# A change to a kernel

A Trainium2 kernel in raw Bass. Each change is traced through the code before it is run; then its result is given, and at the end why.

## The inputs

From the reference program:

~~~python
kernel_name = 'mk_xattn_seq_d1_seqx_r2_d9de99'
~~~

The reference program's inputs, by name, type and shape:

~~~text
x: float32 [16, 512, 1024]
ctx_2048: float32 [16, 512, 1024]
L0_xattn_theta_w: float32 [256, 512]
L0_xattn_theta_b: float32 [256]
L0_xattn_phi_w: float32 [256, 512]
L0_xattn_phi_b: float32 [256]
L0_xattn_g_w: float32 [256, 512]
L0_xattn_g_b: float32 [256]
L0_xattn_w_w: float32 [512, 256]
L0_xattn_w_b: float32 [512]
L0_xattn_bn_gamma: float32 [512]
L0_xattn_bn_beta: float32 [512]
L0_xattn_bn_mean: float32 [512]
L0_xattn_bn_var: float32 [512]
~~~

## The kernel

This version passes the check below. Parts that the changes do not touch are left out, as marked.

~~~python
from contextlib import ExitStack
import concourse.bass as bass
from concourse import mybir
F32 = mybir.dt.float32
F32R = mybir.dt.float32r
BF16 = mybir.dt.bfloat16
ALU = mybir.AluOpType
ACT = mybir.ActivationFunctionType
P = 128
EPS = 1e-5
def xattn_kernel(nc, x, ctx_in, theta_w, theta_b, phi_w, phi_b, g_w, g_b, w_w, w_b,
                 bn_gamma, bn_beta, bn_mean, bn_var, out):
    B, C, N = x.shape
    CI = theta_w.shape[0]
    KC = C // P
    KI = CI // P
    HALF = 512
    NH = N // HALF
    CH = N // P
    QT = 4
    QN = N // QT
    NK = C // 32
    RING = 4
    assert CH * 32 == QN and NH * HALF == N
    HELD = [(0, 0), (0, 1), (0, 2), (1, 1), (1, 2), (1, 3), (2, 2), (2, 3), (3, 0), (3, 3)]
    UPPER = len(HELD) * P
    BANK_SPAN = [(0, 3 * P), (3 * P, 6 * P), (6 * P, UPPER)]
    LOWER = [(3, 2), (0, 3), (1, 0), (2, 1), (3, 1), (2, 0)]
    TURNED_EARLY = [(0, 0, 0), (1, 1, 0), (2, 2, 0), (3, 1, 1), (4, 2, 1), (6, 2, 2), (8, 0, 3)]
    TURNED_LATE = [(5, 3, 1), (7, 3, 2), (9, 3, 3)]
    LAST_OF_BANK = (2, 5, 9)
    PLAIN = [(0, 3, 0), (3, 6, 5), (6, 9, 10), (9, 10, 15)]
    T_BANK = [0, 1, 2, 0]
# ... lines 34 to 40 stand in the diff
        def sb(name, shape, dt=F32):
            return ctx.enter_context(nc.sbuf_tensor(name, shape, dt))
        def sem(name):
            return ctx.enter_context(nc.semaphore(name))
        x_sb = [sb(f"x_sb{p}", [P, KC, N]) for p in range(2)]
        ctx_sb = sb("ctx_sb", [P, NK, QN])
        ctxT = sb("ctxT", [P, RING, C])
        ctxT_hi = sb("ctxT_hi", [P, CH, C], F32R)
        ctxT_lo = sb("ctxT_lo", [P, CH, C], F32R)
        x_hi = sb("x_hi", [P, KC, N], F32R)
        x_lo = sb("x_lo", [P, KC, N], F32R)
        th_hi = sb("th_hi", [P, KI, N], F32R)
        th_lo = sb("th_lo", [P, KI, N], F32R)
# ... lines 54 to 61 left out
        wt_hi = sb("wt_hi", [P, KC, CI], F32R)
        wt_lo = sb("wt_lo", [P, KC, CI], F32R)
        wp_hi = sb("wp_hi", [P, KC, CI], F32R)
        wp_lo = sb("wp_lo", [P, KC, CI], F32R)
        z_hi = sb("z_hi", [P, KC, C], F32R)
        z_lo = sb("z_lo", [P, KC, C], F32R)
        phi_nat = sb("phi_nat", [P, KI, C])
        zb_row = sb("zb_row", [P, C])
        bp_row = sb("bp_row", [P, CI])
        ctx_sum = sb("ctx_sum", [P, C])
        sum_hi = sb("sum_hi", [P, C], F32R)
        sum_lo = sb("sum_lo", [P, C], F32R)
        ident = sb("ident", [P, P])
        ident_r = sb("ident_r", [P, P], F32R)
        ones_r = sb("ones_r", [P, P], F32R)
        junk = sb("junk", [P, KI, C], BF16)
        s_col = sb("s_col", [P, KC])
        p1_raw = sb("p1_raw", [P, KI])
        p1 = sb("p1", [P, KI])
        vec_rows = sb("vec_rows", [5 * KC + 3 * KI, P])
        vec_cols = sb("vec_cols", [P, 5 * KC + 3 * KI])
        bt_col, bp_col, bg_col = (vec_cols[:, 5 * KC + i * KI:5 * KC + (i + 1) * KI] for i in range(3))
        nbp_col = sb("nbp_col", [P, KI])
        tmp = sb("tmp", [P, 8, KC])
        const = sb("const", [P, KC])
        scale = sb("scale", [P, KC])
        m_flat = mt[:, :, :].rearrange("p a b -> p (a b)")
        t_hi = mt[:, 0:2, :].rearrange("p a (b c) -> p (a b) c", b=2)
# ... lines 90 to 103 stand in the diff
        in_w1, in_w2, in_w3, in_vec, in_bp = (sem(n) for n in ("in_w1", "in_w2", "in_w3", "in_vec", "in_bp"))
        in_w4 = sem("in_w4")
        in_ctx = sem("in_ctx")
        in_x = [sem(f"in_x{p}") for p in range(2)]
        stored = sem("stored")
        ident_done, ones_done, ident_r_made = sem("ident_done"), sem("ones_done"), sem("ident_r_made")
        vec_step = sem("vec_step")
        vec_turned = sem("vec_turned")
        root_done = sem("root_done")
# ... lines 113 to 118 stand in the diff
        ctxT_used = sem("ctxT_used")
        sum_split = sem("sum_split")
        x_hi_made, x_lo_made = sem("x_hi_made"), sem("x_lo_made")
        gram_chunk = sem("gram_chunk")
        gram_row = sem("gram_row")
        m_done, m_made = sem("m_done"), sem("m_made")
        gram_f32 = sem("gram_f32")
        gram_hi_made, gram_lo_made = sem("gram_hi_made"), sem("gram_lo_made")
        low_done, low_hi_made, low_lo_made = (sem(n) for n in ("low_done", "low_hi_made", "low_lo_made"))
        s_done, s_made, s_taken = (sem(n) for n in ("s_done", "s_made", "s_taken"))
# ... lines 129 to 135 stand in the diff
            return ap.bitcast(F32)
        def held(tile, j, i):
            at = HELD.index((j, i)) * P
            return tile[:, at:at + P]
        def gram_block(up, low, j, i):
            return held(up, j, i) if (j, i) in HELD else low[:, LOWER.index((j, i)), :]
        def gram_bank(place):
# ... lines 143 to 151 stand in the diff
            body(B - 1, B // 2 - 1, 1, False, False)
# ... lines 153 to 187 stand in the diff
                    load_x(b + 2, par)
            batches(sp, body)
            sp.wait_ge(stored, 16 * KC * B)
        @block.gpsimd
        def _(pool):
            nc.gpsimd.memset(ident[:, :], 0.0).then_inc(ident_done, 1)
            pool.wait_ge(ident_done, 1)
# ... lines 195 to 228 stand in the diff
                    prep_x(b + 1, 1 - par)
            batches(pool, body)
        @block.scalar
        def _(act):
            def hi(dst, src, sem_):
                nc.scalar.activation(dst, src, ACT.Copy).then_inc(sem_, 1)
            def ctx_hi(b, c):
                act.wait_ge(ctxT_made, CH * b + (c + 1))
                hi(ctxT_hi[:, c, :], ctxT[:, c % RING, :], ctxT_hi_made)
            def prep_x(b, half, par):
# ... lines 239 to 269 stand in the diff
                    hi(gram_hi[:, a:z], stage[:, a:z], gram_hi_made)
                next_hi(2)
                for g in range(2):
                    act.wait_ge(low_done, 2 * b + (g + 1))
                    hi(low_hi[:, 3 * g:3 * g + 3, :],
                       LOW_BANK[g][:, 0:3 * P].rearrange("p (j c) -> p j c", j=3), low_hi_made)
                def theta(m):
                    for h in range(NH):
                        act.wait_ge(th_done, NT * b + (NH * m + h + 1))
                        nc.scalar.activation(th_hi[:, m, h * HALF:(h + 1) * HALF], TH_BANK[m][h][:, :],
                                             ACT.Identity, bias=bt_col[:, m:m + 1]).then_inc(th_hi_made, 1)
                next_hi(3)
                theta(0)
                next_hi(4)
                next_hi(5)
                for r, m in enumerate(T_ORDER):
                    act.wait_ge(t_taken, KC * b + (r + 1))
                    hi(t_hi[:, m, :], stage[:, r * CI:(r + 1) * CI], t_hi_made)
                next_hi(6)
                next_hi(7)
                for k in range(KI):
                    act.wait_ge(q_taken, KI * b + (k + 1))
                    hi(q_hi[:, k, :], stage[:, k * C:(k + 1) * C], q_hi_made)
                theta(1)
                if nxt:
                    prep_x(b + 1, half + (1 if par else 0), 1 - par)
            batches(act, body)
        @block.vector
        def _(dve):
            steps = [0]
            def chain(ins):
# ... lines 301 to 365 stand in the diff
                        dve.wait_ge(gram_row, 3 * b + (i + 1))
                    at = a * P - BANK_SPAN[g][0]
                    ins = nc.vector.tensor_tensor(stage[:, a * P:z * P], gbank[g][:, at:at + (z - a) * P],
                                                  f(m_flat[:, m * P:(m + z - a) * P]), ALU.add)
                    if i != 2:
                        ins.then_inc(gram_f32, 1)
                for i, (a, z) in enumerate(BANK_SPAN):
                    dve.wait_ge(gram_hi_made, 3 * b + (i + 1))
                    nc.vector.tensor_tensor(gram_lo[:, a:z], stage[:, a:z], f(gram_hi[:, a:z]),
                                            ALU.subtract).then_inc(gram_lo_made, 1)
                for g in range(2):
                    dve.wait_ge(low_hi_made, 2 * b + (g + 1))
                    nc.vector.tensor_tensor(low_lo[:, 3 * g:3 * g + 3, :],
                                            LOW_BANK[g][:, 0:3 * P].rearrange("p (j c) -> p j c", j=3),
                                            f(low_hi[:, 3 * g:3 * g + 3, :]),
                                            ALU.subtract).then_inc(low_lo_made, 1)
                def theta(m):
                    for h in range(NH):
                        dve.wait_ge(th_hi_made, NT * b + (NH * m + h + 1))
                        cols = slice(h * HALF, (h + 1) * HALF)
# ... lines 386 to 399 stand in the diff
                    dve.wait_ge(t_hi_made, KC * b + (r + 1))
                    nc.vector.tensor_tensor(t_lo[:, m, :], stage[:, r * CI:(r + 1) * CI], f(t_hi[:, m, :]),
                                            ALU.subtract).then_inc(t_lo_made, 1)
                for r, m in enumerate(T_ORDER):
                    dve.wait_ge(t_done, KC * b + (r + 1))
                    nc.vector.scalar_tensor_tensor(out=stage[:, r * CI:(r + 1) * CI], in0=bp_row[:, :],
                                                   scalar=s_col[:, m:m + 1],
                                                   in1=gbank[T_BANK[r]][:, 0:CI],
                                                   op0=ALU.mult, op1=ALU.add).then_inc(t_taken, 1)
                    if r > 0:
                        t_lo_part(r - 1)
                t_lo_part(KC - 1)
                for k in range(KI):
                    nc.vector.tensor_tensor_reduce(junk[:, k, :], S_BANK[:, :], phi_nat[:, k, :], 1.0, 0.0,
                                                   ALU.mult, ALU.add, p1_raw[:, k:k + 1]).then_inc(s_made, 1)
# ... lines 415 to 422 stand in the diff
                                            ALU.subtract).then_inc(q_lo_made, 1)
                dve.wait_ge(s_taken, b + 1)
                for k in range(KI):
                    dve.wait_ge(q_done, KI * b + (k + 1))
                    nc.vector.scalar_tensor_tensor(out=stage[:, k * C:(k + 1) * C], in0=zb_row[:, :],
                                                   scalar=p1[:, k:k + 1], in1=gbank[Q_BANK[k]][:, :],
                                                   op0=ALU.mult, op1=ALU.add).then_inc(q_taken, 1)
                    if k > 0:
                        q_lo_part(k - 1)
                q_lo_part(KI - 1)
                theta(1)
                for m in range(KC):
                    for h in range(NH):
                        cols = slice(h * HALF, (h + 1) * HALF)
                        dve.wait_ge(out_done, NO * b + (NH * m + h + 1))
                        nc.vector.scalar_tensor_tensor(out=x_sb[par][:, m, cols], in0=OUT_BANK[m][h][:, :],
                                                       scalar=const[:, m:m + 1], in1=x_sb[par][:, m, cols],
                                                       op0=ALU.add, op1=ALU.add).then_inc(work_free, 1)
            batches(dve, body)
        @block.tensor
# ... lines 443 to 490 stand in the diff
                    mm(gbank[1][:, 0:3 * P], hi_of(c, 1), ctxT_hi[:, c, P:4 * P], c == 0, False)
# ... lines 492 to 514 stand in the diff
                                 place in LAST_OF_BANK)
                        if place in LAST_OF_BANK:
                            ins.then_inc(gram_row, 1)
                pe.wait_ge(m_made, KC * b + 3)
                turned(TURNED_EARLY)
                pe.wait_ge(m_made, KC * b + 4)
# ... lines 521 to 532 stand in the diff
                                last = k == KC - 1 and w is w_l
                                ins = mm(TH_BANK[m][h][:, :], w, src[:, k, h * HALF:(h + 1) * HALF],
                                         k == 0 and src is x_hi and w is w_h, last)
                                if last:
                                    ins.then_inc(th_done, 1)
                def t_block(r):
                    m = T_ORDER[r]
                    dst = gbank[T_BANK[r]][:, 0:CI]
                    for j in range(KC):
                        g_h, g_l = gram_block(gram_hi, low_hi, j, m), gram_block(gram_lo, low_lo, j, m)
                        mm(dst, g_h, wp_hi[:, j, :], j == 0, False)
                        mm(dst, g_h, wp_lo[:, j, :], False, False)
                        ins = mm(dst, g_l, wp_hi[:, j, :], False, j == KC - 1)
                    ins.then_inc(t_done, 1)
                theta(0, (0, 1))
                pe.wait_ge(gram_f32, 3 * b + 3)
                for g in range(2):
                    for n in range(3):
                        j, i = LOWER[3 * g + n]
# ... lines 552 to 557 stand in the diff
                t_block(1)
                pe.wait_ge(low_lo_made, 2 * b + 2)
                t_block(2)
                pe.wait_ge(t_taken, KC * b + 1)
                t_block(3)
                theta(1, (0, 1))
                pe.wait_ge(t_taken, KC * b + 3)
                for r, j in enumerate(T_ORDER):
                    pe.wait_ge(t_lo_made, KC * b + (r + 1))
                    for k in range(KI):
                        dst = gbank[Q_BANK[k]][:, :]
                        t_h, t_l = t_hi[:, j, k * P:(k + 1) * P], t_lo[:, j, k * P:(k + 1) * P]
                        mm(dst, t_h, z_hi[:, j, :], r == 0, False)
                        mm(dst, t_h, z_lo[:, j, :], False, False)
                        ins = mm(dst, t_l, z_hi[:, j, :], False, r == KC - 1)
                        if r == KC - 1:
                            ins.then_inc(q_done, 1)
                theta(1, (2, 3))
                def out_part(m, k):
                    q_h, q_l = q_hi[:, k, m * P:(m + 1) * P], q_lo[:, k, m * P:(m + 1) * P]
                    for w, src in ((q_h, th_hi), (q_h, th_lo), (q_l, th_hi)):
                        for h in range(NH):
                            last = k == KI - 1 and w is q_l
                            ins = mm(OUT_BANK[m][h][:, :], w, src[:, k, h * HALF:(h + 1) * HALF],
                                     k == 0 and src is th_hi and w is q_h, last)
                            if last:
                                ins.then_inc(out_done, 1)
                pe.wait_ge(q_lo_made, KI * b + 1)
                pe.wait_ge(th_lo_made, NT * b + NH)
                pe.wait_ge(s_taken, b + 1)
                pe.wait_ge(t_taken, KC * b + 4)
                out_part(0, 0)
                out_part(1, 0)
                pe.wait_ge(q_lo_made, KI * b + 2)
                pe.wait_ge(th_lo_made, NT * b + NT)
                out_part(0, 1)
# ... lines 594 to 600 stand in the diff
_INS = ['x', 'ctx_2048', 'L0_xattn_theta_w', 'L0_xattn_theta_b', 'L0_xattn_phi_w', 'L0_xattn_phi_b',
        'L0_xattn_g_w', 'L0_xattn_g_b', 'L0_xattn_w_w', 'L0_xattn_w_b', 'L0_xattn_bn_gamma',
        'L0_xattn_bn_beta', 'L0_xattn_bn_mean', 'L0_xattn_bn_var']
_OUT = ((16, 512, 1024), 'float32')
def kernel(**inputs):
    import numpy as _np
    import concourse.bacc as _bacc
    from concourse import mybir as _mybir
    from concourse.bass_utils import run_bass_kernel_spmd as _run
    nc = _bacc.Bacc("TRN2", target_bir_lowering=False, num_devices=1, dynamic_dma_scratch_size=1024)
    arrays, args = {}, []
    for name in _INS:
        a = _np.ascontiguousarray(inputs[name])
        arrays[f"in_{name}_dram"] = a
        args.append(nc.dram_tensor(f"in_{name}_dram", a.shape, _mybir.dt.from_np(a.dtype), kind="ExternalInput").ap())
    shape, dtype = _OUT
    args.append(nc.dram_tensor("out_0_dram", shape, _mybir.dt.from_np(_np.dtype(dtype)), kind="ExternalOutput").ap())
# ... lines 618 to 620 left out
~~~

## The check

Each version is built for the chip and then run in the instruction-level simulator with its race detector on. The run must end, and the outputs must be finite and agree with the reference within bounds. A version can fail by a data race, a semaphore race, a deadlock, NaN or inf, wrong values, a read of memory that it has not written, or a refusal by the build. The simulator fills memory that was never written with NaN and refuses most reads of bytes that still belong to an earlier tile.

## Change 1, to the kernel above

~~~diff
--- before.py
+++ after.py
@@ -34,7 +34,7 @@
     Q_BANK = [1, 2]
     T_ORDER = [2, 3, 1, 0]
     NW = 5
-    SETUP_GROUPS = 10
+    LO_ON_POOL = 5
     NO = KC * NH
     NT = KI * NH
     with ExitStack() as ctx:
@@ -90,14 +90,17 @@
         t_lo = mt[:, 2:4, :].rearrange("p a (b c) -> p (a b) c", b=2)
         g_nat = x_sb[1][:, 0, :].rearrange("p (k c) -> p k c", k=KI)
         w_nat = x_sb[1][:, 1, :].rearrange("p (m c) -> p m c", m=KC)
-        ws_nat = x_sb[1][:, 2, :].rearrange("p (m c) -> p m c", m=KC)
-        wsT = x_sb[1][:, 3, :].rearrange("p (k o) -> p k o", k=KI)
+        wsT = x_sb[1][:, 1, :].rearrange("p (k o) -> p k o", k=KI)
+        first_half = x_sb[1][:, 2:4, :].rearrange("p a (b c) -> p (a b) c", b=2)
         theta_nat = stage[:, 0:KI * C].rearrange("p (k c) -> p k c", k=KI)
         bg_wide = stage[:, KI * C:KI * C + KI * P].rearrange("p (k c) -> p k c", k=KI)
+        def turned_ctx(b, c):
+            return first_half[:, c - RING, :] if first(b) and c >= RING else ctxT[:, c % RING, :]
         gbank = [ctx.enter_context(nc.psum_tensor(f"gbank{i}", [P, HALF], F32)) for i in range(3)]
         wbank = [ctx.enter_context(nc.psum_tensor(f"wbank{i}", [P, HALF], F32)) for i in range(NW)]
         M_BANK = [wbank[4], wbank[0], wbank[4], wbank[0]]
         S_BANK = wbank[3]
+        Z_BANK = [wbank[3], wbank[1], wbank[2], wbank[3]]
         LOW_BANK = [wbank[4], wbank[0]]
         TH_BANK = [[wbank[1], wbank[2]], [wbank[4], wbank[0]]]
         OUT_BANK = [[wbank[1], wbank[2]], [wbank[3], gbank[0]], [wbank[4], wbank[0]], [wbank[1], wbank[2]]]
@@ -113,6 +116,8 @@
         wide_done = sem("wide_done")
         zb_done, zb_taken = sem("zb_done"), sem("zb_taken")
         split_hi = sem("split_hi")
+        first_lo_pool, first_lo_dve = sem("first_lo_pool"), sem("first_lo_dve")
+        first_x_lo = sem("first_x_lo")
         ctxT_made = sem("ctxT_made")
         ctxT_hi_made = sem("ctxT_hi_made")
         ctxT_lo_made = sem("ctxT_lo_made")
@@ -129,7 +134,7 @@
         th_done, th_hi_made, th_lo_made = (sem(n) for n in ("th_done", "th_hi_made", "th_lo_made"))
         t_done, t_taken, t_hi_made, t_lo_made = (sem(n) for n in ("t_done", "t_taken", "t_hi_made", "t_lo_made"))
         q_done, q_taken, q_hi_made, q_lo_made = (sem(n) for n in ("q_done", "q_taken", "q_hi_made", "q_lo_made"))
-        work_done = sem("work_done")
+        weight_turned, weight_taken = sem("weight_turned"), sem("weight_taken")
         work_free = sem("work_free")
         out_done = sem("out_done")
         def f(ap):
@@ -143,9 +148,12 @@
             i = min(place // 3, 2)
             at = place * P - BANK_SPAN[i][0]
             return gbank[i][:, at:at + P]
+        def first(b):
+            return isinstance(b, int) and b == 0
         def batches(eng, body):
-            with_pairs = (B - 2) // 2
-            with eng.Fori(0, with_pairs) as t:
+            body(0, 0, 0, True, True)
+            body(1, 0, 1, True, True)
+            with eng.Fori(1, B // 2 - 1) as t:
                 body(2 * t, t, 0, True, True)
                 body(2 * t + 1, t, 1, True, True)
             body(B - 2, B // 2 - 1, 0, True, False)
@@ -153,35 +161,37 @@
         block = ctx.enter_context(nc.Block())
         @block.sync
         def _(sp):
-            def load_ctx(b):
+            def load_ctx(b, parts=range(QT)):
                 src = ctx_in[b].rearrange("(k q) (a n) -> a q k n", q=32, a=QT)
-                for a in range(QT):
+                for a in parts:
                     sp.dma_start(ctx_sb[32 * a:32 * a + 32, :, :], src[a]).then_inc(in_ctx, 16)
             def load_x(b, par):
                 sp.dma_start(x_sb[par][:, :, :], x[b].rearrange("(m p) n -> p m n", p=P)).then_inc(in_x[par], 16)
-            sp.dma_start(w_nat, w_w.rearrange("(m p) c -> p m c", p=P)).then_inc(in_w1, 16)
+            load_ctx(0, (0, 1))
             row = 0
-            for v in (w_b, bn_gamma, bn_beta, bn_mean, bn_var, theta_b, phi_b, g_b):
+            for v in (w_b, bn_gamma, bn_beta, bn_mean, bn_var):
                 rows = v.shape[0] // P
                 sp.dma_start(vec_rows[row:row + rows, :], v.rearrange("(m p) -> m p", p=P)).then_inc(in_vec, 16)
                 row += rows
+            sp.dma_start(theta_nat, theta_w.rearrange("(k p) c -> p k c", p=P)).then_inc(in_w4, 16)
+            sp.dma_start(phi_nat[:, :, :], phi_w.rearrange("(k p) c -> p k c", p=P)).then_inc(in_w3, 16)
+            sp.dma_start(w_nat, w_w.rearrange("(m p) c -> p m c", p=P)).then_inc(in_w1, 16)
+            load_x(0, 0)
             sp.dma_start(g_nat, g_w.rearrange("(k p) c -> p k c", p=P)).then_inc(in_w2, 16)
-            load_ctx(0)
-            sp.dma_start(phi_nat[:, :, :], phi_w.rearrange("(k p) c -> p k c", p=P)).then_inc(in_w3, 16)
-            sp.dma_start(theta_nat, theta_w.rearrange("(k p) c -> p k c", p=P)).then_inc(in_w4, 16)
             sp.dma_start(bp_row[:, :], phi_b.partition_broadcast(P)).then_inc(in_bp, 16)
-            load_x(0, 0)
             sp.wait_ge(ctxT_made, CH)
             load_ctx(1)
-            sp.wait_ge(work_done, SETUP_GROUPS - 4)
             sp.wait_ge(zb_done, 1)
+            sp.wait_ge(first_lo_pool, LO_ON_POOL)
+            sp.wait_ge(first_lo_dve, CH - LO_ON_POOL)
+            sp.wait_ge(ctxT_used, CH)
             load_x(1, 1)
             def body(b, half, par, nxt, nxt2):
                 if nxt2:
                     sp.wait_ge(ctxT_made, CH * b + 2 * CH)
                     load_ctx(b + 2)
                 for m in range(KC):
-                    sp.wait_ge(work_free, NO * b + (SETUP_GROUPS + NH * (m + 1)))
+                    sp.wait_ge(work_free, NO * b + NH * (m + 1))
                     sp.dma_start(out[b].rearrange("(m p) n -> m p n", p=P)[m], x_sb[par][:, m, :]).then_inc(stored, 16)
                 if nxt2:
                     sp.wait_ge(stored, b * (16 * KC) + 16 * KC)
@@ -195,34 +205,41 @@
             nc.gpsimd.affine_select(out=ident[:, :], in_=ident[:, :], compare_op=ALU.not_equal, fill=1.0, base=0,
                                     pattern=[[-1, P]], channel_multiplier=1).then_inc(ident_done, 1)
             nc.gpsimd.memset(ones_r[:, :].bitcast(F32), 1.0).then_inc(ones_done, 1)
-            def prep_ctx(b, first=False):
-                for c in range(CH):
-                    src = ctxT[:, c % RING, :]
-                    if first:
-                        pool.wait_ge(ctxT_made, c + 1)
-                    else:
-                        if c == 0:
-                            pool.wait_ge(sum_split, 2 * b)
-                        pool.wait_ge(ctxT_hi_made, CH * b + (c + 1))
-                        nc.gpsimd.tensor_tensor(ctxT_lo[:, c, :], src, f(ctxT_hi[:, c, :]),
-                                                ALU.subtract).then_inc(ctxT_lo_made, 1)
-                    if c == 0:
-                        nc.gpsimd.tensor_copy(ctx_sum[:, :], src).then_inc(ctxT_used, 1)
-                    else:
-                        pool.wait_ge(ctxT_used, CH * b + c)
-                        if c == CH - 1:
-                            nc.gpsimd.tensor_tensor(sum_hi[:, :], ctx_sum[:, :], src, ALU.add).then_inc(sum_split, 1)
-                        nc.gpsimd.tensor_tensor(ctx_sum[:, :], ctx_sum[:, :], src, ALU.add).then_inc(ctxT_used, 1)
+            def lo_part(b, c, sem_):
+                nc.gpsimd.tensor_tensor(ctxT_lo[:, c, :], turned_ctx(b, c), f(ctxT_hi[:, c, :]),
+                                        ALU.subtract).then_inc(sem_, 1)
+            def sum_up(b, c):
+                src = turned_ctx(b, c)
+                if c == 0:
+                    nc.gpsimd.tensor_copy(ctx_sum[:, :], src).then_inc(ctxT_used, 1)
+                else:
+                    pool.wait_ge(ctxT_used, CH * b + c)
+                    if c == CH - 1:
+                        nc.gpsimd.tensor_tensor(sum_hi[:, :], ctx_sum[:, :], src, ALU.add).then_inc(sum_split, 1)
+                    nc.gpsimd.tensor_tensor(ctx_sum[:, :], ctx_sum[:, :], src, ALU.add).then_inc(ctxT_used, 1)
+            def sum_rest(b):
                 pool.wait_ge(ctxT_used, CH * b + CH)
                 pool.wait_ge(sum_split, 2 * b + 1)
                 nc.gpsimd.tensor_tensor(sum_lo[:, :], ctx_sum[:, :], f(sum_hi[:, :]), ALU.subtract).then_inc(sum_split, 1)
+            def prep_ctx(b):
+                pool.wait_ge(sum_split, 2 * b)
+                for c in range(CH):
+                    pool.wait_ge(ctxT_hi_made, CH * b + (c + 1))
+                    lo_part(b, c, ctxT_lo_made)
+                    sum_up(b, c)
+                sum_rest(b)
             def prep_x(b, par):
                 for k in range(KC):
                     pool.wait_ge(x_hi_made, KC * b + (k + 1))
                     nc.gpsimd.tensor_tensor(x_lo[:, k, :], x_sb[par][:, k, :], f(x_hi[:, k, :]),
                                             ALU.subtract).then_inc(x_lo_made, 1)
-            prep_ctx(0, first=True)
-            prep_x(0, 0)
+            for c in range(LO_ON_POOL):
+                pool.wait_ge(ctxT_hi_made, c + 1)
+                lo_part(0, c, first_lo_pool)
+            pool.wait_ge(ctxT_made, CH)
+            for c in range(CH):
+                sum_up(0, c)
+            sum_rest(0)
             def body(b, half, par, nxt, nxt2):
                 if nxt:
                     prep_ctx(b + 1)
@@ -239,31 +256,46 @@
                 act.wait_ge(in_x[par], 16 * half + 16)
                 for k in range(KC):
                     hi(x_hi[:, k, :], x_sb[par][:, k, :], x_hi_made)
+            src = ctx_in[0].rearrange("(k q) (a n) -> a q k n", q=32, a=QT)
+            for a in (2, 3):
+                act.dma_start(ctx_sb[32 * a:32 * a + 32, :, :], src[a]).then_inc(in_ctx, 16)
+            row = 5 * KC
+            for v in (theta_b, phi_b, g_b):
+                rows = v.shape[0] // P
+                act.dma_start(vec_rows[row:row + rows, :], v.rearrange("(m p) -> m p", p=P)).then_inc(in_vec, 16)
+                row += rows
             act.wait_ge(ident_done, 2)
+            nc.scalar.activation(tmp[:, 7, :], ident[:, 0:KC], ACT.Sqrt)
             hi(ident_r[:, :], ident[:, :], ident_r_made)
-            act.wait_ge(vec_step, 2)
-            nc.scalar.activation(tmp[:, 1, :], tmp[:, 0, :], ACT.Sqrt).then_inc(root_done, 1)
             for c in range(CH):
                 ctx_hi(0, c)
-            for g in range(KC):
-                act.wait_ge(work_done, 3 + g)
-                hi(z_hi[:, g, :], wbank[(2 + g) % NW][:, :], split_hi)
-            for g, dst in ((6, wp_hi[:, 0:2, :]), (7, wp_hi[:, 2:4, :]), (8, wt_hi[:, 0:2, :]), (9, wt_hi[:, 2:4, :])):
-                act.wait_ge(work_done, g + 1)
-                hi(dst, wbank[g % NW][:, :].rearrange("p (k c) -> p k c", k=2), split_hi)
-            prep_x(0, 0, 0)
+                if c == 1:
+                    act.wait_ge(vec_step, 2)
+                    nc.scalar.activation(tmp[:, 1, :], tmp[:, 0, :], ACT.Sqrt).then_inc(root_done, 1)
+            for g, (bank, dst) in enumerate(((wbank[1], wt_hi[:, 0:2, :]), (wbank[2], wt_hi[:, 2:4, :]),
+                                             (wbank[3], wp_hi[:, 0:2, :]), (wbank[0], wp_hi[:, 2:4, :]))):
+                act.wait_ge(weight_turned, g + 1)
+                hi(dst, bank[:, :].rearrange("p (k c) -> p k c", k=2), split_hi)
             def body(b, half, par, nxt, nxt2):
                 def next_hi(c):
                     if nxt:
                         act.wait_ge(gram_chunk, CH * b + (c + 1))
                         ctx_hi(b + 1, c)
                 for i in range(KC):
+                    if first(b):
+                        if i == 0:
+                            act.wait_ge(in_x[0], 16)
+                        hi(x_hi[:, i, :], x_sb[0][:, i, :], x_hi_made)
                     if i < KC - 1:
                         act.wait_ge(m_done, (KC - 1) * b + (i + 1))
                     else:
                         next_hi(0)
                         act.wait_ge(gram_chunk, CH * b + CH)
                     hi(mt[:, i, :], M_BANK[i][:, :], m_made)
+                if first(b):
+                    for j, bank in enumerate(Z_BANK):
+                        act.wait_ge(weight_turned, 7 + j)
+                        hi(z_hi[:, j, :], bank[:, :], split_hi)
                 next_hi(1)
                 for i, (a, z) in enumerate(BANK_SPAN):
                     act.wait_ge(gram_f32, 3 * b + (i + 1))
@@ -301,65 +333,89 @@
                 steps[0] += 1
                 ins.then_inc(vec_step, 1)
                 dve.wait_ge(vec_step, steps[0])
-            def transpose_chunk(b, c, free):
-                if free:
-                    dve.wait_ge(ctxT_used, CH * b + (c + 1 - RING))
-                nc.vector.transpose(ctxT[:, c % RING, :].rearrange("p (k q) -> p k q", q=32),
+            def transpose_chunk(b, c):
+                if not first(b):
+                    if isinstance(b, int) and b == 1 and c < RING:
+                        dve.wait_ge(ctxT_used, c + 1)
+                    else:
+                        dve.wait_ge(ctxT_used, CH * b + (c + 1 - RING))
+                nc.vector.transpose(turned_ctx(b, c).rearrange("p (k q) -> p k q", q=32),
                                     ctx_sb[:, :, 32 * c:32 * c + 32]).then_inc(ctxT_made, 1)
-            dve.wait_ge(vec_turned, 1)
-            chain(nc.vector.tensor_copy(vec_cols[:, :], gbank[1][:, 0:5 * KC + 3 * KI]))
             wb_, gamma_, beta_, mean_, var_ = (vec_cols[:, i * KC:(i + 1) * KC] for i in range(5))
             ve, root, r0, r2, r3, r4, wm = (tmp[:, i, :] for i in range(7))
+            dve.wait_ge(in_ctx, 16 * QT)
+            transpose_chunk(0, 0)
+            dve.wait_ge(vec_turned, 1)
+            chain(nc.vector.tensor_copy(vec_cols[:, :], wbank[3][:, 0:5 * KC + 3 * KI]))
             chain(nc.vector.tensor_scalar(ve, var_, EPS, None, ALU.add))
+            transpose_chunk(0, 1)
+            transpose_chunk(0, 2)
+            transpose_chunk(0, 3)
             dve.wait_ge(root_done, 1)
             chain(nc.vector.reciprocal(r0, root))
+            transpose_chunk(0, 4)
             chain(nc.vector.tensor_tensor(r2, r0, r0, ALU.mult))
+            transpose_chunk(0, 5)
             chain(nc.vector.tensor_tensor(r3, r2, ve, ALU.mult))
+            transpose_chunk(0, 6)
             chain(nc.vector.tensor_scalar(r4, r3, -0.5, 1.5, ALU.mult, ALU.add))
+            transpose_chunk(0, 7)
             chain(nc.vector.tensor_tensor(r2, r0, r4, ALU.mult))
+            for c in range(LO_ON_POOL, CH):
+                dve.wait_ge(ctxT_hi_made, c + 1)
+                nc.vector.tensor_tensor(ctxT_lo[:, c, :], turned_ctx(0, c), f(ctxT_hi[:, c, :]),
+                                        ALU.subtract).then_inc(first_lo_dve, 1)
             chain(nc.vector.tensor_tensor(scale[:, :], r2, gamma_, ALU.mult))
+            dve.wait_ge(in_w1, 16)
+            for m in range(KC):
+                nc.vector.tensor_scalar(w_nat[:, m, :], w_nat[:, m, :], scale[:, m:m + 1], 1.0 / N,
+                                        ALU.mult, ALU.mult).then_inc(wide_done, 1)
             chain(nc.vector.tensor_tensor(wm, wb_, mean_, ALU.subtract))
             chain(nc.vector.tensor_tensor(r3, wm, scale[:, :], ALU.mult))
             chain(nc.vector.tensor_tensor(const[:, :], r3, beta_, ALU.add))
-            nc.vector.tensor_scalar(nbp_col[:, :], bp_col[:, :], float(N), None, ALU.mult).then_inc(wide_done, 1)
-            dve.wait_ge(in_w1, 16)
-            for m in range(KC):
-                nc.vector.tensor_scalar(ws_nat[:, m, :], w_nat[:, m, :], scale[:, m:m + 1], 1.0 / N,
-                                        ALU.mult, ALU.mult).then_inc(wide_done, 1)
+            chain(nc.vector.tensor_scalar(nbp_col[:, :], bp_col[:, :], float(N), None, ALU.mult))
             dve.wait_ge(ones_done, 1)
             for k in range(KI):
                 nc.vector.tensor_scalar(bg_wide[:, k, :], f(ones_r[:, :]), bg_col[:, k:k + 1], None,
                                         ALU.mult).then_inc(wide_done, 1)
+            for g, (bank, dh, dl) in enumerate(((wbank[1], wt_hi[:, 0:2, :], wt_lo[:, 0:2, :]),
+                                                (wbank[2], wt_hi[:, 2:4, :], wt_lo[:, 2:4, :]),
+                                                (wbank[3], wp_hi[:, 0:2, :], wp_lo[:, 0:2, :]),
+                                                (wbank[0], wp_hi[:, 2:4, :], wp_lo[:, 2:4, :]))):
+                dve.wait_ge(split_hi, g + 1)
+                nc.vector.tensor_tensor(dl, bank[:, :].rearrange("p (k c) -> p k c", k=2), f(dh),
+                                        ALU.subtract).then_inc(weight_taken, 1)
+            def first_x_lo_part(k):
+                dve.wait_ge(x_hi_made, k + 1)
+                nc.vector.tensor_tensor(x_lo[:, k, :], x_sb[0][:, k, :], f(x_hi[:, k, :]),
+                                        ALU.subtract).then_inc(first_x_lo, 1)
+            def z_lo_part(j):
+                dve.wait_ge(split_hi, 5 + j)
+                nc.vector.tensor_tensor(z_lo[:, j, :], Z_BANK[j][:, :], f(z_hi[:, j, :]),
+                                        ALU.subtract).then_inc(weight_taken, 1)
+            first_x_lo_part(0)
+            dve.wait_ge(weight_turned, 6)
             for k in range(KI):
-                dve.wait_ge(work_done, k + 1)
-                nc.vector.tensor_copy(wsT[:, k, :], wbank[k][:, :]).then_inc(work_free, 1)
-            dve.wait_ge(in_ctx, 16 * QT)
-            def first_lo(c):
-                dve.wait_ge(ctxT_hi_made, c + 1)
-                nc.vector.tensor_tensor(ctxT_lo[:, c, :], ctxT[:, c % RING, :], f(ctxT_hi[:, c, :]),
-                                        ALU.subtract).then_inc(ctxT_lo_made, 1)
-            for c in range(CH):
-                transpose_chunk(0, c, c >= RING)
-                if c > 0:
-                    first_lo(c - 1)
-            first_lo(CH - 1)
-            for g in range(KC):
-                dve.wait_ge(split_hi, g + 1)
-                nc.vector.tensor_tensor(z_lo[:, g, :], wbank[(2 + g) % NW][:, :], f(z_hi[:, g, :]),
-                                        ALU.subtract).then_inc(work_free, 1)
+                nc.vector.tensor_copy(wsT[:, k, :], wbank[1 + k][:, :]).then_inc(weight_taken, 1)
+            for k in range(1, KC):
+                first_x_lo_part(k)
+            z_lo_part(0)
+            z_lo_part(1)
+            dve.wait_ge(in_ctx, 32 * QT)
+            transpose_chunk(1, 0)
+            z_lo_part(2)
+            transpose_chunk(1, 1)
+            transpose_chunk(1, 2)
+            z_lo_part(3)
+            transpose_chunk(1, 3)
             dve.wait_ge(zb_done, 1)
-            nc.vector.tensor_copy(zb_row[:, :], gbank[0][:, :]).then_inc(zb_taken, 1)
-            for g, dh, dl in ((6, wp_hi[:, 0:2, :], wp_lo[:, 0:2, :]), (7, wp_hi[:, 2:4, :], wp_lo[:, 2:4, :]),
-                              (8, wt_hi[:, 0:2, :], wt_lo[:, 0:2, :]), (9, wt_hi[:, 2:4, :], wt_lo[:, 2:4, :])):
-                dve.wait_ge(split_hi, g - 1)
-                nc.vector.tensor_tensor(dl, wbank[g % NW][:, :].rearrange("p (k c) -> p k c", k=2), f(dh),
-                                        ALU.subtract).then_inc(work_free, 1)
+            nc.vector.tensor_copy(zb_row[:, :], wbank[1][:, :]).then_inc(zb_taken, 1)
             dve.wait_ge(in_bp, 16)
             def body(b, half, par, nxt, nxt2):
-                if nxt:
+                if nxt and not first(b):
                     dve.wait_ge(in_ctx, b * (16 * QT) + 32 * QT)
                     for c in range(RING):
-                        transpose_chunk(b + 1, c, True)
+                        transpose_chunk(b + 1, c)
                 for i, (a, z, m) in enumerate(PLAIN):
                     g = min(i, 2)
                     if i < 3:
@@ -386,14 +442,19 @@
                         nc.vector.scalar_tensor_tensor(out=th_lo[:, m, cols], in0=TH_BANK[m][h][:, :],
                                                        scalar=bt_col[:, m:m + 1], in1=f(th_hi[:, m, cols]),
                                                        op0=ALU.add, op1=ALU.subtract).then_inc(th_lo_made, 1)
-                dve.wait_ge(s_done, b + 1)
-                for i in range(KC):
-                    nc.vector.tensor_tensor_reduce(junk[:, 0, i * P:(i + 1) * P], S_BANK[:, i * P:(i + 1) * P], ident[:, :], 1.0, 0.0,
-                                                   ALU.mult, ALU.add, s_col[:, i:i + 1]).then_inc(s_made, 1)
+                def columns_of_s():
+                    dve.wait_ge(s_done, b + 1)
+                    for i in range(KC):
+                        nc.vector.tensor_tensor_reduce(junk[:, 0, i * P:(i + 1) * P], S_BANK[:, i * P:(i + 1) * P], ident[:, :], 1.0, 0.0,
+                                                       ALU.mult, ALU.add, s_col[:, i:i + 1]).then_inc(s_made, 1)
+                if not first(b):
+                    columns_of_s()
                 theta(0)
                 if nxt:
-                    transpose_chunk(b + 1, 4, True)
-                    transpose_chunk(b + 1, 5, True)
+                    transpose_chunk(b + 1, 4)
+                    transpose_chunk(b + 1, 5)
+                if first(b):
+                    columns_of_s()
                 dve.wait_ge(s_made, 6 * b + KC)
                 def t_lo_part(r):
                     m = T_ORDER[r]
@@ -415,8 +476,8 @@
                 dve.wait_ge(s_made, 6 * b + 6)
                 nc.vector.tensor_tensor(p1[:, :], p1_raw[:, :], nbp_col[:, :], ALU.add).then_inc(s_taken, 1)
                 if nxt:
-                    transpose_chunk(b + 1, 6, True)
-                    transpose_chunk(b + 1, 7, True)
+                    transpose_chunk(b + 1, 6)
+                    transpose_chunk(b + 1, 7)
                 def q_lo_part(k):
                     dve.wait_ge(q_hi_made, KI * b + (k + 1))
                     nc.vector.tensor_tensor(q_lo[:, k, :], stage[:, k * C:(k + 1) * C], f(q_hi[:, k, :]),
@@ -443,48 +504,54 @@
         def _(pe):
             def mm(dst, lhsT, rhs, start, stop):
                 return nc.tensor.matmul(dst, lhsT, rhs, start=start, stop=stop, skip_group_check=True)
-            def setup():
+            def turn_vectors():
                 pe.wait_ge(ident_done, 2)
                 pe.wait_ge(in_vec, 16 * 8)
                 rows = 5 * KC + 3 * KI
-                nc.tensor.transpose(gbank[1][:, 0:rows], vec_rows[:, :], ident[0:rows, 0:rows]).then_inc(vec_turned, 1)
-                pe.wait_ge(wide_done, 1 + KC)
-                for k in range(KI):
-                    for m in range(KC):
-                        ins = nc.tensor.transpose(wbank[k][:, m * P:(m + 1) * P], ws_nat[:, m, k * P:(k + 1) * P],
-                                                  ident[:, :])
-                    ins.then_inc(work_done, 1)
-                pe.wait_ge(in_w2, 16)
-                pe.wait_ge(work_free, KI)
-                for j in range(KC):
-                    for k in range(KI):
-                        ins = nc.tensor.matmul(wbank[(2 + j) % NW][:, :], g_nat[:, k, j * P:(j + 1) * P], wsT[:, k, :],
-                                               start=k == 0, stop=k == KI - 1)
-                    ins.then_inc(work_done, 1)
-                pe.wait_ge(wide_done, 1 + KC + KI)
-                for k in range(KI):
-                    ins = nc.tensor.matmul(gbank[0][:, :], bg_wide[:, k, :], wsT[:, k, :], start=k == 0,
-                                           stop=k == KI - 1)
-                ins.then_inc(zb_done, 1)
-                for name, nat, first in ((in_w3, phi_nat, 6), (in_w4, theta_nat, 8)):
+                nc.tensor.transpose(wbank[3][:, 0:rows], vec_rows[:, :], ident[0:rows, 0:rows]).then_inc(vec_turned, 1)
+            def turn_theta_phi():
+                for name, nat, banks in ((in_w4, theta_nat, (wbank[1], wbank[2])), (in_w3, phi_nat, (wbank[3], wbank[0]))):
                     pe.wait_ge(name, 16)
+                    if nat is phi_nat:
+                        pe.wait_ge(vec_step, 1)
                     for g in range(2):
-                        pe.wait_ge(work_free, first + g - NW + 1)
                         for j in range(2):
                             for k in range(KI):
                                 c = 2 * g + j
-                                ins = nc.tensor.transpose(
-                                    wbank[(first + g) % NW][:, j * CI + k * P:j * CI + (k + 1) * P],
-                                    nat[:, k, c * P:(c + 1) * P], ident[:, :])
-                        ins.then_inc(work_done, 1)
-            setup()
-            pe.wait_ge(zb_taken, 1)
-            pe.wait_ge(work_free, SETUP_GROUPS)
+                                ins = nc.tensor.transpose(banks[g][:, j * CI + k * P:j * CI + (k + 1) * P],
+                                                          nat[:, k, c * P:(c + 1) * P], ident[:, :])
+                        ins.then_inc(weight_turned, 1)
+            def turn_w():
+                pe.wait_ge(wide_done, KC)
+                for k in range(KI):
+                    pe.wait_ge(weight_taken, 1 + k)
+                    for m in range(KC):
+                        ins = nc.tensor.transpose(wbank[1 + k][:, m * P:(m + 1) * P], w_nat[:, m, k * P:(k + 1) * P],
+                                                  ident[:, :])
+                    ins.then_inc(weight_turned, 1)
+            def make_z():
+                pe.wait_ge(in_w2, 16)
+                pe.wait_ge(weight_taken, 6)
+                for j in range(KC):
+                    if j == 3:
+                        pe.wait_ge(weight_taken, 7)
+                    for k in range(KI):
+                        ins = nc.tensor.matmul(Z_BANK[j][:, :], g_nat[:, k, j * P:(j + 1) * P], wsT[:, k, :],
+                                               start=k == 0, stop=k == KI - 1)
+                    ins.then_inc(weight_turned, 1)
+                pe.wait_ge(weight_taken, 8)
+                pe.wait_ge(wide_done, KC + KI)
+                for k in range(KI):
+                    ins = nc.tensor.matmul(wbank[1][:, :], bg_wide[:, k, :], wsT[:, k, :], start=k == 0,
+                                           stop=k == KI - 1)
+                ins.then_inc(zb_done, 1)
+            turn_vectors()
             pe.wait_ge(ident_r_made, 1)
             def body(b, half, par, nxt, nxt2):
                 def hi_of(c, i):
                     return ctxT_hi[:, c, i * P:(i + 1) * P]
-                pe.wait_ge(work_free, NO * b + (SETUP_GROUPS + 4 - NO))
+                if not first(b):
+                    pe.wait_ge(work_free, NO * b + (4 - NO))
                 for c in range(CH):
                     pe.wait_ge(ctxT_hi_made, CH * b + (c + 1))
                     mm(gbank[0][:, 0:3 * P], hi_of(c, 0), ctxT_hi[:, c, 0:3 * P], c == 0, False)
@@ -492,23 +559,40 @@
                     mm(gbank[2][:, 0:2 * P], hi_of(c, 2), ctxT_hi[:, c, 2 * P:4 * P], c == 0, False)
                     mm(gbank[2][:, 2 * P:4 * P], hi_of(c, 3),
                        ctxT_hi[:, c, :].rearrange("p (k q) -> p k q", q=P)[:, 0::3, :], False, False)
+                if first(b):
+                    turn_theta_phi()
                 for i in range(KC):
-                    if i < 2:
-                        pe.wait_ge(work_free, NO * b + (SETUP_GROUPS + (5, 6)[i] - NO))
+                    if i >= 2:
+                        pe.wait_ge(m_made, KC * b + (i - 1))
+                    elif first(b):
+                        if i == 1:
+                            pe.wait_ge(weight_taken, 4)
                     else:
-                        pe.wait_ge(m_made, KC * b + (i - 1))
+                        pe.wait_ge(work_free, NO * b + ((5, 6)[i] - NO))
+                    if first(b) and i == KC - 1:
+                        turn_w()
                     for c in range(CH):
-                        if i == 0:
-                            pe.wait_ge(ctxT_lo_made, CH * b + (c + 1))
+                        if i == 0 and first(b):
+                            if c < LO_ON_POOL:
+                                pe.wait_ge(first_lo_pool, c + 1)
+                            else:
+                                pe.wait_ge(first_lo_dve, c + 1 - LO_ON_POOL)
+                        elif i == 0:
+                            pe.wait_ge(ctxT_lo_made, CH * b + (c + 1 - CH))
                         ins = mm(M_BANK[i][:, :], hi_of(c, i), ctxT_lo[:, c, :], c == 0, c == CH - 1)
                         if i == KC - 1:
                             ins.then_inc(gram_chunk, 1)
                     if i < KC - 1:
                         ins.then_inc(m_done, 1)
-                pe.wait_ge(work_free, NO * b + (SETUP_GROUPS + 3 - NO))
-                pe.wait_ge(sum_split, 2 * b + 2)
-                mm(S_BANK[:, :], ones_r[:, :], sum_hi[:, :], True, False)
-                mm(S_BANK[:, :], ones_r[:, :], sum_lo[:, :], False, True).then_inc(s_done, 1)
+                def column_sums():
+                    pe.wait_ge(sum_split, 2 * b + 2)
+                    mm(S_BANK[:, :], ones_r[:, :], sum_hi[:, :], True, False)
+                    mm(S_BANK[:, :], ones_r[:, :], sum_lo[:, :], False, True).then_inc(s_done, 1)
+                if first(b):
+                    make_z()
+                else:
+                    pe.wait_ge(work_free, NO * b + (3 - NO))
+                    column_sums()
                 def turned(blocks):
                     for place, j, i in blocks:
                         ins = mm(gram_bank(place), mt[:, j, i * P:(i + 1) * P], ident_r[:, :], False,
@@ -521,12 +605,17 @@
                 turned(TURNED_LATE)
                 def theta(m, ks):
                     for k in ks:
-                        if k == 0 and m == 0:
-                            pe.wait_ge(work_free, NO * b + SETUP_GROUPS)
+                        if k == 0 and m == 0 and first(b):
+                            pe.wait_ge(weight_taken, 9)
+                            pe.wait_ge(zb_taken, 1)
+                        elif k == 0 and m == 0:
+                            pe.wait_ge(work_free, NO * b)
                         if k == 0 and m == 1:
                             pe.wait_ge(low_lo_made, 2 * b + 2)
-                        if m == 0:
-                            pe.wait_ge(x_lo_made, KC * b + (k + 1))
+                        if m == 0 and first(b):
+                            pe.wait_ge(first_x_lo, k + 1)
+                        elif m == 0:
+                            pe.wait_ge(x_lo_made, KC * b + (k + 1 - KC))
                         w_h, w_l = wt_hi[:, k, m * P:(m + 1) * P], wt_lo[:, k, m * P:(m + 1) * P]
                         for w, src in ((w_h, x_hi), (w_h, x_lo), (w_l, x_hi)):
                             for h in range(NH):
@@ -552,6 +641,9 @@
                         ins = nc.tensor.transpose(LOW_BANK[g][:, n * P:(n + 1) * P], held(stage, i, j), ident[:, :])
                     ins.then_inc(low_done, 1)
                 theta(0, (2, 3))
+                if first(b):
+                    pe.wait_ge(weight_taken, 10)
+                    column_sums()
                 pe.wait_ge(gram_lo_made, 3 * b + 3)
                 pe.wait_ge(low_lo_made, 2 * b + 1)
                 t_block(0)
@@ -594,7 +686,7 @@
                 out_part(1, 1)
                 for m in (2, 3):
                     if m == 3:
-                        pe.wait_ge(work_free, NO * b + (SETUP_GROUPS + NH))
+                        pe.wait_ge(work_free, NO * b + NH)
                     out_part(m, 0)
                     out_part(m, 1)
             batches(pe, body)
~~~

### Trace

1. The hunks in order.
   - Constants: `SETUP_GROUPS` goes, `LO_ON_POOL = 5` arrives.
   - Views: `wsT` moves onto `w_nat`'s bytes in `x_sb[1][:, 1, :]`. `first_half` covers `x_sb[1][:, 2:4, :]`, and `turned_ctx` picks it for b = 0, c >= 4. `Z_BANK` is wbank 3, 1, 2, 3.
   - Semaphores: `first_lo_pool`, `first_lo_dve`, `first_x_lo`, `weight_turned`, `weight_taken`; `work_done` goes.
   - `batches`: batches 0 and 1 are peeled, and the loop starts at 1.
   - Sync: reordered loads, new waits before `load_x(1, 1)`, and `work_free` counts without the setup offset.
   - GpSimd: `prep_ctx` is split into `lo_part`, `sum_up` and `sum_rest`.
   - ScalarE: two ctx DMAs, three vector DMAs, a table-warming Sqrt, weight splits; x_hi and z_hi move into body 0.
   - VectorE: setup is interleaved with transposes, and chunks (1,0) to (1,3) are transposed before body 0.
   - TensorE: setup is broken into `turn_theta_phi`, `turn_w` and `make_z`, placed inside body 0.

2. Sizes: C = 512, N = 1024, CI = 256, so KC = 4, KI = 2, CH = 8, RING = 4, NO = 8. `first_half` has 4 chunks of 512, so c - RING = 0..3 is in bounds. `tmp[:, 7, :]` is the last of 8 slots and is in bounds.

3. Are the split loads counted correctly? `in_ctx` gets two DMAs from sync and two from ScalarE, and VectorE waits for `16 * QT` = 64, the full total. `in_vec` gets five plus three, and TensorE waits for 128. Only totals are awaited. `load_ctx(1)` follows `ctxT_made` >= 8, so batch 0's ctx_sb has been read. This closes.

4. Does the early setup stall? VectorE transposes (0,0), copies vec_cols (step 1), makes `ve` (step 2), transposes 1 to 3, then waits `root_done`. ScalarE does `ctx_hi(0,0)` and `ctx_hi(0,1)`, which need `ctxT_made` 1 and 2, then waits `vec_step` 2. Both are met before VectorE's wait, so it goes on.

5. wbank[3] holds the vector transpose, and phi reuses it after `pe.wait_ge(vec_step, 1)`. VectorE's copy is that first step, so the bank is free. Overwriting w_nat with wsT follows `dve.wait_ge(weight_turned, 6)`: four theta and phi groups plus two `turn_w` groups. The reads of w_nat are over by then. This closes.

6. Who reads chunks 4 to 7 of batch 0? VectorE writes them with `turned_ctx(b, c)` into `first_half`. ScalarE's helper is outside every hunk and still reads `hi(ctxT_hi[:, c, :], ctxT[:, c % RING, :], ctxT_hi_made)`. For c = 4 it reads ctxT slot 0, which holds chunk 0. So `ctxT_hi[4]` is chunk 0 rounded, and `lo` becomes chunk 4 minus chunk 0. The Gram sum has hi·hi and the cross terms but no lo·lo, so batch 0's Gram matrix is wrong by a term of full size. Is this also a race? VectorE awaits `ctxT_hi_made` up to 8 before any chunk of batch 1 overwrites ctxT, so the accesses are ordered. It is a value fault, visible only if the run ends.

7. TensorE body 0. The hi·hi products need `ctxT_hi_made` 8. `turn_theta_phi` gives `weight_turned` 4. i = 0 needs five pool and three VectorE lo parts, which come without further conditions. i = 1 waits `weight_taken` 4: ScalarE splits the four groups (`split_hi` 1 to 4) and VectorE subtracts. i = 2 waits `m_made` 1 and i = 3 waits `m_made` 2. Then `turn_w` needs `wide_done` 4 and `weight_taken` 2, both met, and makes `weight_turned` 6. The i = 3 matmuls then raise `gram_chunk` to 8.

8. ScalarE body 0, with nxt True from `body(0, 0, 0, True, True)`. Trips i = 0, 1, 2 do x_hi, wait `m_done` and write mt. Trip i = 3 does the last x_hi (`x_hi_made` 4) and then calls `next_hi(0)`. That waits `gram_chunk` 1, which is met, and calls `ctx_hi(1, 0)`: `act.wait_ge(ctxT_made, CH * b + (c + 1))` with b = 1, c = 0 asks for 9. The z splits, `hi(z_hi[:, j, :], bank[:, :], split_hi)`, stand after the whole i loop.

9. Who brings `ctxT_made` from 8 to 9? Only `transpose_chunk(1, 0)` on VectorE. Before it in VectorE's order come `first_x_lo_part(0)`, the wait for `weight_turned` 6, the wsT copies (`weight_taken` 6), `first_x_lo_part(1..3)` and then `z_lo_part(0)` and `z_lo_part(1)`. The x parts need at most `x_hi_made` 4, which step 8 gives. `z_lo_part(0)` does `dve.wait_ge(split_hi, 5 + j)`, so it asks for 5.

10. Can `split_hi` reach 5 another way? It is incremented by the four weight splits in setup, giving 4, and then only by the z splits in body 0. The z splits sit behind ScalarE's wait for `ctxT_made` 9. VectorE cannot pass `split_hi` 5 to issue the transpose that makes 9. Both streams run in program order, and the Trainium skill's overview says engines meet only through semaphores. So the cycle is closed: ScalarE waits for VectorE's chunk (1,0), and VectorE waits for ScalarE's z_hi[0].

11. Could `ctxT_made` already be 9? VectorE transposes chunks 0 to 7 of batch 0 exactly once each before this point, giving 8, and body 0 skips its own four through `if nxt and not first(b)`. So it is not.

12. The rest of the machine at that point. `make_z` has `weight_taken` 6 and writes wbank[3], wbank[1] and wbank[2] for j = 0, 1, 2. At j = 3 it waits `weight_taken` 7, which needs `z_lo_part(0)`. GpSimd finishes batch 0's sums and waits `ctxT_hi_made` 9 in `prep_ctx(1)`. Sync waits `zb_done`. Everything joins the same standstill.

13. Is a race met before the standstill? Each theta/phi bank is written by TensorE, read by ScalarE after `weight_turned`, then by VectorE after `split_hi`, and rewritten after `weight_taken`. wbank[4] and wbank[0] change hands through `m_done` and `m_made`. VectorE's three lo parts read chunks it wrote itself, but through `ctxT_hi_made`, which ScalarE raises after waiting for `ctxT_made`. bg_wide goes into columns of `stage` past theta_nat. None of these overlaps unordered.

14. Two faults stand: the stale hi of chunks 4 to 7, which would give wrong values, and the wait cycle between ScalarE and VectorE in body 0. The cycle does not depend on timing and stops the run before any output of batch 0 is computed, so it is met first. The forecast is a hang.

Verdict before the run: it deadlocks (chance of passing: 2 in 100).

### Result

The version deadlocked.

~~~text
DeadlockException: Deadlock detected!
simulate(): machine quiescent with 33 timeline(s) still parked — deadlock:
  core 0 I-1216: parked on SemWait { wait: SyncWait { sync_type: semaphore, id: 119, ant_name: Some("split_hi"), wait_mode: sem_ge_imm, wait_value: Some(5), wait_reg: None }, receive_overhead_ns: 7 }
  core 0 I-2034: parked on SemWait { wait: SyncWait { sync_type: semaphore, id: 155, ant_name: Some("weight_taken"), wait_mode: sem_ge_imm, wait_value: Some(7), wait_reg: None }, receive_overhead_ns: 29 }
  core 0 I-303: parked on SemWait { wait: SyncWait { sync_type: semaphore, id: 124, ant_name: Some("ctxT_hi_made"), wait_mode: sem_ge_imm, wait_value: Some(9), wait_reg: None }, receive_overhead_ns: 35 }
[cut]
~~~

## Trying a fix

Steps 8 to 10 found it: VectorE's `split_hi` 5, with TensorE's `weight_taken` 7 and GpSimd's `ctxT_hi_made` 9 behind it; ScalarE's `ctxT_made` 9 lies likely in the cut. Batch 0 must split z before `next_hi(0)`. Step 6's stale chunk read needs `turned_ctx` too.

~~~diff
--- before.py
+++ after.py
@@ -252,5 +252,5 @@
             def ctx_hi(b, c):
                 act.wait_ge(ctxT_made, CH * b + (c + 1))
-                hi(ctxT_hi[:, c, :], ctxT[:, c % RING, :], ctxT_hi_made)
+                hi(ctxT_hi[:, c, :], turned_ctx(b, c), ctxT_hi_made)
             def prep_x(b, half, par):
                 act.wait_ge(in_x[par], 16 * half + 16)
@@ -290,5 +290,6 @@
                         act.wait_ge(m_done, (KC - 1) * b + (i + 1))
                     else:
-                        next_hi(0)
+                        if not first(b):
+                            next_hi(0)
                         act.wait_ge(gram_chunk, CH * b + CH)
                     hi(mt[:, i, :], M_BANK[i][:, :], m_made)
@@ -297,4 +298,5 @@
                         act.wait_ge(weight_turned, 7 + j)
                         hi(z_hi[:, j, :], bank[:, :], split_hi)
+                    next_hi(0)
                 next_hi(1)
                 for i, (a, z) in enumerate(BANK_SPAN):
~~~

The z splits need only `weight_turned` 7 to 10, and the last of these needs `weight_taken` 7, which no longer waits on batch 1. VectorE then makes `ctxT_made` 9 for the moved `next_hi(0)`. `m_made` 4 still comes before z. The new ScalarE reads of `first_half` end before `load_x(1, 1)`, through the first_lo counts. A hidden ordering fault later in body 0 remains possible, but the printed counts agree, so a pass is likely. Chance of passing: 86 in 100.

The patched version passed the check.

The run confirms that the wait cycle is gone and that batch 0's values agree with the reference; the patched version was not run on a chip. The patch cures both faults, though the `turned_ctx(b, c)` line was not tested alone. It gives up no overlap with the `i == 3` products: change 1 already puts `transpose_chunk(1, 0)` behind `z_lo_part(1)`, whose z group TensorE makes only after those products. ScalarE's wait for `ctxT_made` 9 is not among the printed messages; it follows from the code, and the run ends once `next_hi(0)` stands behind the z splits.

## Why change 1 failed

The deciding rule comes from the code: two in-order streams each wait before the increment that the other needs. A chip would hang as well, since the Trainium skill's overview lets engines synchronise only through semaphores. In the earlier kernel all z splits stood in setup, ahead of any `next_hi`. For the second fault the rule is that every reader follows the buffer; before the change each chunk lay in `ctxT`.

The trace in hindsight. The forecast was right. Steps 8 to 10 decided it, and step 11 closed the last escape by counting `ctxT_made` at 8.

Step 6's stale read is plain in the code: the patched version reads `turned_ctx(b, c)` there. The wrong chunks were written to `ctxT_hi`, but the failing run stopped before any output could show them. Step 13 closes the races only for the accesses it lists.

To carry over. When setup work is moved into a peeled first iteration, list each engine's waits and increments in program order and look for a wait, here that of a prefetch for the next batch, that now stands ahead of an increment its own producer needs. When a buffer gains a second home, check every reader, helpers outside the diff included.
